# A change to a kernel

A Trainium2 kernel in raw Bass. Each change is traced through the code before it is run; then its result is given, and at the end why.

## The inputs

The reference program's inputs, by name, type and shape:

~~~text
L0_attn_x: float32 [8, 1024, 256]
L0_attn_ln_w: float32 [256]
L0_attn_ln_b: float32 [256]
L0_attn_Wq: float32 [256, 256]
L0_attn_bq: float32 [256]
L0_attn_Wk: float32 [256, 256]
L0_attn_bk: float32 [256]
L0_attn_Wv: float32 [256, 256]
L0_attn_bv: float32 [256]
L0_attn_Wo: float32 [256, 256]
L0_attn_bo: float32 [256]
L0_ffn_gate_w: float32 [256, 8]
L0_ffn_Wg: float32 [8, 256, 512]
L0_ffn_Wu: float32 [8, 256, 512]
L0_ffn_Wd: float32 [8, 512, 256]
~~~

## The kernel

This version passes the check below. Parts that the changes do not touch are left out, as marked.

~~~python
from contextlib import ExitStack
import concourse.bass as bass
import numpy as np
from concourse import mybir
ACT = mybir.ActivationFunctionType
ALU = mybir.AluOpType
AX_X = mybir.AxisListType.X
F32 = mybir.dt.float32
F32R = mybir.dt.float32r
BF16 = mybir.dt.bfloat16
U32 = mybir.dt.uint32
P = 128
LN_EPS = 1e-5
NHEAD = 16
NEXPERT = 8
DMA = 16
HPG = 4
KEYS_W = 32
NPART = 2
LANE = 64
LANES = P // LANE
NPAIR = HPG // LANES
RING = 3
PROBS = 3
KEPT = 3
SCORE_LIMIT = 78.0
VALUE_LIMIT = 20.0
class Tally:
    def __init__(self, sem, per):
        self.sem, self.per, self.base, self.count, self.limit = sem, per, 0, 0, per
    def start(self, n, spans=1):
        self.base, self.count, self.limit = n * self.per, 0, spans * self.per
    def mark(self, instruction):
        instruction.then_inc(self.sem, 1)
        self.count += 1
        assert self.count <= self.limit
# ... lines 37 to 39 left out
    def settle(self, eng, wait=None):
        if wait:
            wait(eng, self.sem, self.base + self.count)
        else:
            eng.wait_ge(self.sem, self.base + self.count)
    def end(self):
        assert self.count == self.limit, (self.count, self.limit)
def build(nc, x, ln_w, ln_b, wq_t, wk_t, wv_t, wo_t, bq, bk, bv, bo, gate_w, wg, wu, wd,
          cos, sin, ident, row0, heads, out):
    T, D = x.shape
    NB = 8
    S = T // NB
    TT = S // P
    DC = D // P
    HALF = S // 2
    HT = HALF // P
    HD = D // NHEAD
    HR = HD // 2
    NG = NHEAD // HPG
    KT = S // P
# ... lines 60 to 63 left out
    SCALE = float(HD) ** -0.5
    E = NEXPERT
    CAP = 2 * S // E
    BE = NB * E
    LISTS = 2 * BE
    F = wg.shape[2]
    FC = F // P
    q_dram = nc.dram_tensor("q_parts", (NB, NPART, 2, HR, NHEAD, S), F32).ap()
    k_dram = nc.dram_tensor("k_parts", (NB, NPART, 2, HR, NHEAD, S), F32).ap()
    shift_dram = nc.dram_tensor("shift_parts", (NB, NG, NPART, HPG * KT, P), F32).ap()
    o_dram = nc.dram_tensor("o_sums", (NB, 2, NG, HPG, 2, HD, HALF), F32).ap()
    rec_dram = nc.dram_tensor("den_recs", (NB, 2, NHEAD, HALF), F32).ap()
    xn_dram = nc.dram_tensor("xn_rows", (T, D), F32).ap()
    outer = ExitStack()
    with outer:
        def sem(name):
            return outer.enter_context(nc.semaphore(name))
        def keep(name, shape, dt):
            return outer.enter_context(nc.sbuf_tensor(name, shape, dt))
        ident_sb = keep("ident_sb", [P, P], F32)
        row0_sb = keep("row0_sb", [LISTS, 1], F32)
# ... lines 85 to 89 left out
def program(nc, ctx, g):
    (T, D, NB, S, TT, DC, HALF, HT, HD, HR, NG, KT, STEPS, ROWS, SHIFT, FULL, SCALE, E, CAP, BE, LISTS, F, FC) = (
        g[k] for k in "T D NB S TT DC HALF HT HD HR NG KT STEPS ROWS SHIFT FULL SCALE E CAP BE LISTS F FC".split())
# ... lines 93 to 96 left out
    UNITS = NB * HALVES // ST
# ... lines 98 to 100 left out
    x, out, q_dram, k_dram, shift_dram, o_dram, rec_dram, xn_dram = (
        g[k] for k in "x out q_dram k_dram shift_dram o_dram rec_dram xn_dram".split())
    ident_sb, row0_sb, affinity, top_gate, top_row = (
# ... lines 104 to 108 left out
    def sem(name):
        return ctx.enter_context(nc.semaphore(name))
    w_hi = [sb(f"w_hi{i}", [P, DC, D], F32R) for i in range(4)]
    w_lo = [sb(f"w_lo{i}", [P, DC, D], F32R) for i in range(4)]
    WQ, WK, WV, WO = range(4)
    cos_sb, sin_sb = sb("cos_sb", [P, S]), sb("sin_sb", [P, S])
    gate_sb = sb("gate_sb", [P, DC, KEYS_W])
    lnw_sb, lnb_sb = sb("lnw_sb", [P, DC]), sb("lnb_sb", [P, DC])
    bq_sb, bk_sb = sb("bq_sb", [P, 2]), sb("bk_sb", [P, 2])
    bv_sb, bo_sb = sb("bv_sb", [P, D]), sb("bo_sb", [P, D])
    minus_half = sb("minus_half", [P, HT])
    heads_sb, heads_bf = sb("heads_sb", [P, KEYS_W]), sb("heads_bf", [P, KEYS_W], BF16)
# ... lines 121 to 124 left out
    xin, xn, z = (sb(n, [P, HT, D]) for n in ("xin", "xn", "z"))
# ... lines 126 to 129 left out
    grown, offset = sb("grown", [P, KEPT, TT]), sb("offset", [P, KEPT, TT])
    xnT = sb("xnT", [P, DC, HALF])
    znT = sb("znT", [P, DC, HALF])
    zn_hi, zn_lo = sb("zn_hi", [P, DC, S], F32R), sb("zn_lo", [P, DC, S], F32R)
    lg_max, lg_sum, lg_rec = (sb(n, [P, HT]) for n in ("lg_max", "lg_sum", "lg_rec"))
    lg, lg_exp = sb("lg", [P, HT, E]), sb("lg_exp", [P, HT, E])
    qk = sb("qk", [P, 4, HALF])
    rot = sb("rot", [P, 4, HALF])
    square = [sb(f"square{i}", [P, HALF], BF16) for i in range(4)]
    parts = [sb(f"parts{i}", [P, NPART, 2, HALF], F32R) for i in range(2)]
    v_sb = sb("v_sb", [P, KT, D])
    q_stack = [sb(f"q_stack{i}", [P, NPAIR, S], F32R) for i in range(2)]
    k_stack = [sb(f"k_stack{i}", [P, NPAIR, S], F32R) for i in range(2)]
    v_ones = [sb(f"v_ones{i}", [P, KT, HPG, KEYS_W]) for i in range(2)]
# ... lines 144 to 148 left out
    num, rec = sb("num", [P, DC, HALF]), sb("rec", [P, DC, HALF])
# ... lines 150 to 186 left out
        sem(n) for n in ("row_cast", "row_added", "top_merged", "top_spread"))
    w_in, w_high, w_split = sem("w_in"), sem("w_high"), sem("w_split")
    rows_set = sem("rows_set")
    gathered = [sem(f"gathered{i}") for i in range(2)]
    scattered = [sem(f"scattered{i}") for i in range(UNITS)]
    xt_full, x_high, x_split = sem("xt_full"), sem("x_high"), sem("x_split")
# ... lines 193 to 199 stand in the diff
    stats1_done, stats2_done, rstd1_done, rstd2_done = (
# ... lines 201 to 209 stand in the diff
    stack_in = [sem(f"stack_in{i}") for i in range(2)]
    max_full, max_free, max_turned = sem("max_full"), sem("max_free"), sem("max_turned")
    shift_ready, shift_out, shift_in = sem("shift_ready"), sem("shift_out"), sem("shift_in")
# ... lines 213 to 219 left out
    dve_a = Tally(sem("dve_a"), 10)
    dve_b = Tally(sem("dve_b"), 2)
    dve_f = Tally(sem("dve_f"), 4)
    rotated, sq_ready, v_peaked, bound_ready = (sem(n) for n in ("rotated", "sq_ready", "v_peaked", "bound_ready"))
    dve_d = Tally(sem("dve_d"), 8)
    dve_t = Tally(sem("dve_t"), 3 * CAP // 8)
# ... lines 226 to 245 stand in the diff
    NFIRST, NNEXT = len(FIRST_JOBS), len(NEXT_JOBS) + len(PREV_JOBS)
    class Jobs:
        def __init__(self, base, by_cycle, order=None):
            self.base, self.by_cycle = base, by_cycle
            order = order or [by_cycle[c] for c in sorted(by_cycle)]
            self.offset = {job: i for i, job in enumerate(order)}
        def before(self, job):
            return self.base + self.offset[job]
        def done(self, job):
            return self.base + (self.offset[job] + 1)
        def drained(self, job):
# ... lines 257 to 269 stand in the diff
                    sum(by_act(other) == by_act(job) for other in FIRST_JOBS[:self.offset[job] + 1]))
    first_jobs = FirstJobs(0, None, FIRST_JOBS)
    NACT = sum(by_act(job) for job in FIRST_JOBS)
    last_jobs = jobs_of(NB - 1)
# ... lines 274 to 279 stand in the diff
    LOW_CYCLE = (28, 29, 30)
    END_BANKS = {("wo", q): (q // 2, q % 2) for q in range(QUARTERS)}
    ROUTER_CYCLE = (9, 19)
# ... lines 283 to 285 left out
    PARTS_DMA = 2 * DMA
    STACK_DMA = 4 * LANES * DMA
# ... lines 288 to 299 left out
    raw_weights = [probs[0][:, i, :].rearrange("p (c n) -> p c n", c=DC) for i in range(4)]
# ... lines 301 to 303 left out
    def hold(eng, s, value):
        need(eng, s, value)
        if not isinstance(value, int):
            eng.sem_inc(passed, 1)
# ... lines 308 to 311 left out
    def passes_on(eng, *counts):
        for s, n in counts:
            eng.sem_inc(s, n)
# ... lines 315 to 340 stand in the diff
                    sp.dma_start(q_stack[par][row:row + 2 * HD, :, cols].bitcast(F32),
                                 q_dram[b, :, :, :, heads, cols].rearrange("p a i h n -> (p a i) h n"))\
                      .then_inc(loaded, DMA)
                    sp.dma_start(q_stack[par][row + 2 * HD:row + 3 * HD, :, cols].bitcast(F32),
                                 q_dram[b, 0, :, :, heads, cols].rearrange("a i h n -> (a i) h n"))\
                      .then_inc(loaded, DMA)
                if 1 in which:
                    sp.dma_start(k_stack[par][row:row + HD, :, cols].bitcast(F32),
                                 k_dram[b, 0, :, :, heads, cols].rearrange("a i h n -> (a i) h n"))\
                      .then_inc(loaded, DMA)
                    sp.dma_start(k_stack[par][row + HD:row + 3 * HD, :, cols].bitcast(F32),
# ... lines 352 to 360 stand in the diff
                store_part(n, th, src)
        def shift_rows(b, hg, wide):
            u = b * NG + hg
            with sp.If(wide):
                hold(sp, shift_ready, u + 1)
# ... lines 366 to 374 left out
        def store_o(b, il):
            i = b * 2 * NG + il
            hold(sp, o_copied, i + 1)
            to, of = o_dram[b, il % 2, il // 2], o_sb[il % 2]
            sp.dma_start(to[:, 1, 0, :], of[HD:P:KEYS_W, :]).then_inc(o_out[il % 2], DMA)
            for j in range(HPG):
                sp.dma_start(to[j, 0, :, :], of[j * KEYS_W:j * KEYS_W + HD, :]).then_inc(o_out[il % 2], DMA)
# ... lines 382 to 395 left out
        def spread_rec(d, qh):
# ... lines 397 to 400 left out
            for c in range(DC):
                src = rec_dram[d, qh, c * HPC:(c + 1) * HPC].unsqueeze(1).to_broadcast([HPC, HD, HALF])
                sp.dma_start(rec[:, c, :], src).then_inc(sums_in, DMA)
# ... lines 404 to 411 left out
        def load_weights(e):
            for raw, dram in zip(w_raw, (wg, wu, wd)):
                sp.dma_start(raw, dram[e].rearrange("(c p) n -> p c n", p=P)).then_inc(w_in, DMA)
        def attend(b, nxt, prev):
# ... lines 416 to 436 left out
            else:
                sp.wait_ge(xn_out, 2 * DMA * NB)
                sp.wait_ge(side_free, jobs.base)
# ... lines 440 to 454 left out
            load_den(b, 0)
            load_num(b, 0)
            spread_rec(b, 0)
# ... lines 458 to 469 stand in the diff
        attend(NB - 1, None, NB - 2)
        store_o(NB - 1, 2 * NG - 1)
        load_den(NB - 1, 1)
# ... lines 473 to 479 left out
        for e in range(2, E):
            sp.wait_ge(w_split, WEIGHTS * e)
            load_weights(e)
# ... lines 483 to 494 stand in the diff
                           .rearrange("(t p) n -> p t n", p=P)).then_inc(x_in, DMA)
        def deviations(n, th):
            u = 2 * n + th
            pool_a.start(u)
            for stats_done, mv, ve, rstd, rstd_done in ((stats1_done, mv1, ve1, rstd1, rstd1_done),
                                                        (stats2_done, mv2, ve2, rstd2, rstd2_done)):
                hold(pool, stats_done, u + 1)
                pool_a.mark(pool.tensor_scalar(ve[:, :], mv[:, :, 1], LN_EPS, None, ALU.add))
                pool_a.settle(pool, hold)
                pool.tensor_tensor(rstd[:, :], ve[:, :], minus_half[:, :], ALU.pow).then_inc(rstd_done, 1)
            pool_a.end()
# ... lines 506 to 519 left out
        def gather(unit):
            e, bp, par = unit // UNITS, unit % UNITS, unit % 2
# ... lines 522 to 525 left out
            for t in range(ST):
                pool.indirect_dma_start(xs[par][:, t, :], None, xn_dram[:, :],
                                        bass.IndirectOffsetOnAxis(ap=rows_now[bp][:, t:t + 1], axis=0))\
                    .then_inc(gathered[par], DMA)
        def scatter(unit):
            e, bp, par = unit // UNITS, unit % UNITS, unit % 2
# ... lines 532 to 538 left out
        def attend(b, nxt, prev):
# ... lines 540 to 551 left out
            if nxt is not None:
                squares(nxt, 1)
                if nxt + 1 < NB:
# ... lines 555 to 566 stand in the diff
        for b in range(1, NB - 1):
            attend(b, b + 1, b - 1)
        attend(NB - 1, None, NB - 2)
        pool.wait_ge(xn_out, 2 * DMA * NB)
        pool.wait_ge(parts_ready, 2 * NB)
        pool.wait_ge(top_spread, 2)
        pool.wait_ge(side_free, last_jobs.done(("lists",)))
# ... lines 574 to 579 left out
        for bp in range(UNITS):
            pool.wait_ge(scattered[bp], ST * DMA * E)
    @block.scalar
    def _(act):
        def router(n, th):
            act.wait_ge(lg_ready, 2 * n + th + 1)
            act.activation(lg_exp[:, :, :], lg[:, :, :], ACT.Exp).then_inc(lg_exped, 1)
        def high_weights(e, m):
            act.wait_ge(w_in, WEIGHTS * DMA * (e + 1))
            act.copy(we_hi[e % 2][m], w_raw[m]).then_inc(w_high, 1)
        def turned(unit):
            for c in range(DC):
                act.wait_ge(xt_full, DC * unit + c + 1)
                act.copy(x_hi[:, c, :], xt_ps[c]).then_inc(x_high, 1)
        def high(unit, f):
            act.wait_ge(h_done, FC * unit + f + 1)
            act.copy(h_hi[:, f, :], h[f % 2]).then_inc(h_high, 1)
# ... lines 597 to 608 left out
        def attend(b, nxt, prev):
            for s in range(STEPS):
                at = b * STEPS + s
                need(act, pv_done, at - steps_since(s) + 1)
                for i in range(NPAIR):
                    p = NPAIR * s + i
                    act.wait_ge(qk_done, b * PAIRS + p + 1)
                    act.activation(probs[probs_of(s)][:, 2 * i:2 * i + 2, :], score[ring_of(p)][:, :, :], ACT.Exp,
                                   scale=SCALE).then_inc(exp_done, 1)
                for th in range(2):
                    if nxt is not None and s == 2 * ROUTER_CYCLE[th] + 1:
                        router(nxt, th)
                for m in range(WEIGHTS):
                    if nxt is None and s == 2 * WEIGHT_CYCLE[m] + 1:
# ... lines 623 to 663 stand in the diff
            attend(b, b + 1, b - 1)
        attend(NB - 1, None, NB - 2)
        act.wait_ge(parts_out, NB * 2 * PARTS_DMA)
# ... lines 667 to 671 left out
    def _(pe):
        def PASSES(w):
            return (w_hi[w], zn_hi), (w_lo[w], zn_hi), (w_hi[w], zn_lo)
        def turn_half(bank, n, src, ready, th, c):
            pe.wait_ge(ready, 2 * n + th + 1)
# ... lines 677 to 679 left out
        def logits(bank, jobs, th):
            pe.wait_ge(*jobs.drained(("x", th, DC - 1)))
# ... lines 682 to 686 left out
        def project(bank, n, th, k):
            w, a = ((WQ, 0), (WQ, 1), (WK, 0), (WK, 1))[k]
            pe.wait_ge(zn_ready, 2 * n + th + 1)
# ... lines 690 to 694 left out
        def project_v(bank, n, pair):
            pe.wait_ge(zn_ready, 2 * n + 2)
            for t2 in range(2):
                t = 2 * pair + t2
                for i, (wt, zt) in enumerate(PASSES(WV)):
                    for c in range(DC):
                        last = pe.matmul(bank[:, t2 * D:(t2 + 1) * D], zt[:, c, t * P:(t + 1) * P], wt[:, c, :],
                                         start=i == 0 and c == 0, stop=i == 2 and c == DC - 1)
# ... lines 703 to 709 stand in the diff
                for a in range(2):
                    last = pe.matmul(bank[s * KEYS_W:(s + 1) * KEYS_W, :], heads_bf[:, :], square[2 * s + a][:, :],
                                     start=a == 0, stop=a == 1)
            return last
        def turn_peaks(bank, n):
            pe.wait_ge(v_peaked, n + 1)
            if n == 0:
                pe.wait_ge(*first_jobs.drained(("square", 1)))
# ... lines 718 to 742 left out
        def run_job(jobs, job, n, d, bank):
            kind, args = job[0], job[1:]
            if kind in "xz":
                src, ready = (xn, xn_ready) if kind == "x" else (z, z_ready)
                if n == 0 and args[0] == 1:
                    src = late_xn if kind == "x" else late_z
# ... lines 749 to 765 left out
            last.then_inc(side_full, 1)
        def maxima(b, hg, at):
            u, n = b * NG + hg, HPG * KT
            par = hg % 2
# ... lines 770 to 780 left out
            pe.wait_ge(max_free, u * n + n)
            pe.transpose(score[0][0:n, 0, 0:P], row_max[:, :], ident_sb[:, :]).then_inc(max_turned, 1)
            pe.wait_ge(shift_in, (u + 1) * SHIFT_DMA)
# ... lines 784 to 789 stand in the diff
                for w in range(LANES):
                    rows = slice(w * LANE, w * LANE + FULL)
                    last = pe.matmul(score[ring_of(p)][:, w, :], k_stack[par][rows, i, kt * P:(kt + 1) * P],
                                     q_stack[par][rows, i, qh * HALF:(qh + 1) * HALF],
                                     start=True, stop=True)
                last.then_inc(qk_done, 1)
        def weigh(b, s):
            par, kt = (s // (2 * KT)) % 2, s % KT
            if kt == 0:
                need(pe, o_copied, b * 2 * NG + s // KT)
            if s % (2 * KT) == 0:
                pe.wait_ge(v_ones_ready, b * NG + (s // (2 * KT) + 1))
# ... lines 802 to 806 left out
        def attend(b, nxt, prev):
            wide = scores_wide(pe, b)
            jobs = jobs_of(b)
            for c in range(CYCLES):
                if c % KT == 0:
# ... lines 812 to 819 stand in the diff
                scores(b, 2 * c)
                for s in (2 * c - 2, 2 * c - 1):
                    if s >= 0:
                        weigh(b, s)
                    elif prev is not None:
                        weigh(prev, STEPS + s)
                scores(b, 2 * c + 1)
                if c in jobs.by_cycle:
                    job = jobs.by_cycle[c]
# ... lines 829 to 843 stand in the diff
        for b in range(1, NB - 1):
            attend(b, b + 1, b - 1)
        attend(NB - 1, None, NB - 2)
        def turn(unit):
            pe.wait_ge(gathered[unit % 2], ST * DMA * (unit // 2 + 1))
            for c in range(DC):
                need(pe, x_split, DC * unit + c - 1)
                if unit in (2, 3):
                    pe.wait_ge(side_free, end_jobs.done(("wo", 2 * (unit - 2) + c)))
# ... lines 853 to 888 left out
        for unit in range(E * UNITS):
# ... lines 890 to 894 left out
            if unit == 0:
                pe.wait_ge(o_copied, NB * 2 * NG)
                pe.wait_ge(side_free, end_jobs.base)
# ... lines 898 to 903 left out
    def _(dve):
        def stats_of(n, src, mv, done):
# ... lines 906 to 911 left out
            last.then_inc(done, 1)
        def scaled(to, src, mv, rstd, ready=None):
            for t in range(HT):
                last = dve.tensor_scalar(to[:, t, :], src[:, t, :], mv[:, t, 0:1], rstd[:, t:t + 1],
                                         ALU.subtract, ALU.mult)
            last.then_inc(ready, 1)
        def norm1(n, th):
            u = 2 * n + th
            dve_n.start(u)
# ... lines 921 to 928 stand in the diff
            dve.wait_ge(rstd1_done, u + 1)
            kept = (slice(None), n % KEPT, slice(th * HT, (th + 1) * HT))
            dve.tensor_scalar(grown[kept], rstd1[:, :], 1.0, None, ALU.add)
            dve.scalar_tensor_tensor(offset[kept], mv1[:, :, 0], -1.0, rstd1[:, :], ALU.mult, ALU.mult)
            if u > 1:
                dve.wait_ge(xn_out, DMA * u)
            to, of = (late_xn, late_x) if u == 1 else (xn, xin)
            scaled(to, of, mv1, rstd1, xn_ready)
            dve.wait_ge(xn_ready, u + 1)
            stats_of(n, to, mv2, stats2_done)
            dve_n.end()
        def norm3(n, th):
            dve.wait_ge(rstd2_done, 2 * n + th + 1)
            if n == 0 and th == 1:
                scaled(late_z, late_xn, mv2, rstd2, z_ready)
            else:
                scaled(z, xn, mv2, rstd2, z_ready)
        def turned_x(bank, th, c):
            dve.tensor_copy(xnT[:, c, :], bank[:, :]).then_inc(side_free, 1)
        def turned_z(bank, n, th, c, drained):
            if c == 0:
                need(dve, lg_ready, 2 * n + th)
            dve.tensor_scalar(znT[:, c, :], bank[:, :], lnw_sb[:, c:c + 1], lnb_sb[:, c:c + 1],
# ... lines 952 to 967 stand in the diff
            dve.transpose(turned, bank[:, 0:P]).then_inc(side_free, 1)
            dve.wait_ge(*jobs_drained(n, ("logits", th)))
            view = turned.rearrange("p (s e) -> p s e", e=KEYS_W)[:, :, 0:E]
            dve_a.mark(dve.tensor_reduce(lg_max[:, :], view, AX_X, ALU.max))
            dve_a.settle(dve)
            dve.tensor_tensor(lg[:, :, :], view, lg_max[:, :].unsqueeze(2).to_broadcast([P, HT, E]),
                              ALU.subtract).then_inc(lg_ready, 1)
# ... lines 975 to 985 left out
        def biased(bank, k):
            bias = (bq_sb, bk_sb)[k // 2]
            dve.tensor_scalar(qk[:, k, :], bank[:, :], bias[:, k % 2:k % 2 + 1], None, ALU.add)\
               .then_inc(side_free, 1)
        def products(jobs, th, s):
            cols = slice(th * HALF, (th + 1) * HALF)
            dve.wait_ge(*jobs.drained(("qk", th, 2 * s + 1)))
            a, b = qk[:, 2 * s, :], qk[:, 2 * s + 1, :]
# ... lines 994 to 999 stand in the diff
            last = dve.tensor_tensor(qk[:, 2 * s + 1, :], rot[:, 2, :], rot[:, 3, :], ALU.add)
            if s == 1:
                last.then_inc(rotated, 1)
            elif n == 0:
                last.then_inc(half_turned, 1)
            else:
                dve_a.mark(last)
        def norm_peaks(bank, th):
            dve.tensor_reduce(peaks[0:2 * KEYS_W, th:th + 1], bank[0:2 * KEYS_W, :], AX_X, ALU.max)\
               .then_inc(side_free, 1)
        def value_peak(jobs):
            dve.wait_ge(*jobs.drained(("v", KT // 2 - 1)))
            dve.tensor_reduce(peaks[:, 2:3], v_sb[:, :, :].rearrange("p t d -> p (t d)"), AX_X,
                              ALU.max, apply_absolute_value=True).then_inc(v_peaked, 1)
        def limits(bank, n):
# ... lines 1015 to 1018 left out
            dve.tensor_scalar(terms[:, KEYS_W + P:KEYS_W + 2 * P], bank[0:1, 3 * P:4 * P], -LIMIT / VALUE_LIMIT, None,
                              ALU.mult).then_inc(side_free, 1)
# ... lines 1021 to 1023 left out
            to = bound[:, n:n + 1] if isinstance(n, int) else bound[:, bass.ds(n, 1)]
# ... lines 1025 to 1030 left out
        def split(n, th, s):
            u = 2 * n + th
            if s == 0:
                dve.wait_ge(parts_out, u * PARTS_DMA)
                dve_a.settle(dve)
            else:
                dve.wait_ge(rotated, u + 1)
            to, of = parts[s], qk[:, 2 * s:2 * s + 2, :]
            dve_a.mark(dve.tensor_copy(to[:, 0, :, :], of))
            dve_a.settle(dve)
            last = dve.tensor_tensor(to[:, 1, :, :], of, to[:, 0, :, :], ALU.subtract)
            if s == 0:
                dve_a.mark(last)
            else:
# ... lines 1045 to 1051 stand in the diff
            if pair == 0:
                need(dve, v_ones_ready, NG * n)
            for t in range(2):
                last = dve.tensor_tensor(v_sb[:, 2 * pair + t, :], bank[:, t * D:(t + 1) * D], bv_sb[:, :], ALU.add)
            last.then_inc(side_free, 1)
# ... lines 1057 to 1059 left out
        def add_base(bank, d, quarter):
# ... lines 1061 to 1064 left out
            last.then_inc(side_free, 1)
        def affinities_in(bank):
            blocks = P // KEYS_W
            dve.tensor_copy(top_scores.rearrange("l (t s r) -> l t s r", t=blocks, s=HT),
                            bank[0:LISTS, :].rearrange("l (s t r) -> l t s r", s=HT, t=blocks)).then_inc(side_free, 1)
        def order_lists():
# ... lines 1071 to 1077 left out
            dve.tensor_scalar(row_f[own, :], row_f[own, :], row0_sb[own, :], None, ALU.add).then_inc(row_added, 1)
            dve.tensor_scalar(row_f[other, :], row_f[other, :], row0_sb[other, :], float(HALF), ALU.add, ALU.add)\
               .then_inc(row_added, 1)
        def merge_lists(bank):
# ... lines 1082 to 1087 left out
            dve.tensor_tensor(gates_all.rearrange("p e b h -> p h b e"),
                              first_wins.rearrange("p h (b e) -> p h b e", e=E),
                              gates_of[1].rearrange("p h (b e) -> p h b e", e=E), ALU.max).then_inc(top_spread, 1)
            dve.tensor_tensor(first_wins, first_wins, gates_of[1], ALU.is_ge)
            dve.tensor_tensor(first_rows, first_rows, rows_of[1], ALU.subtract).then_inc(top_merged, 1)
            dve.wait_ge(top_merged, 3)
            dve.tensor_tensor(first_rows, first_rows, first_wins, ALU.mult).then_inc(top_merged, 1)
# ... lines 1095 to 1110 left out
        def expert_unit(unit):
            e, bp, par = unit // UNITS, unit % UNITS, unit % 2
# ... lines 1113 to 1138 left out
        def take(jobs, job, n, d, bank):
            kind, args = job[0], job[1:]
            dve.wait_ge(side_full, jobs.done(job))
            if kind == "x":
                turned_x(bank, *args)
            elif kind == "z":
                turned_z(bank, n, *args, jobs.drained(job))
            elif kind == "logits":
                logits(bank, n, *args)
            elif kind == "qk":
                biased(bank, args[1])
            elif kind == "square":
                norm_peaks(bank, *args)
            elif kind == "v":
                values(bank, n, *args)
            elif kind == "peak":
                limits(bank, n)
            elif kind == "wo":
                add_base(bank, d, *args)
            elif kind == "lists":
                merge_lists(bank)
            else:
                affinities_in(bank)
# ... lines 1162 to 1169 left out
        def quarter_split(d, quarter):
            cols = slice(quarter % 2 * 2 * P, (quarter % 2 + 1) * 2 * P)
# ... lines 1172 to 1214 left out
        def attend(b, nxt, prev):
            wide = scores_wide(dve, b)
            jobs = jobs_of(b)
            for c in range(CYCLES):
                if c % KT == 0:
                    with dve.If(wide):
                        maxima(b, c // KT)
                    with dve.Else():
                        passes_on(dve, (max_free, HPG * KT), (dve_b.sem, dve_b.per), (shift_ready, 1))
# ... lines 1224 to 1265 left out
                if c in jobs.by_cycle:
                    take(jobs, jobs.by_cycle[c], nxt, prev, side[:, :])
                if nxt is None and c in LOW_CYCLE:
# ... lines 1269 to 1328 stand in the diff
        attend(NB - 1, None, NB - 2)
        copy_o(NB - 1, 2 * NG - 1)
        turned(0)
        for unit in range(E * UNITS):
            expert_unit(unit)
def kernel(**inputs):
# ... lines 1335 to 1338 left out
    NB, S, D = x.shape
    HD = D // NHEAD
# ... lines 1341 to 1361 left out
    args = {k: nc.dram_tensor(f"in_{k}", v.shape, mybir.dt.from_np(v.dtype), kind="ExternalInput").ap()
# ... lines 1363 to 1367 left out
~~~

## The check

Each version is built for the chip and then run in the instruction-level simulator with its race detector on. The run must end, and the outputs must be finite and agree with the reference within bounds. A version can fail by a data race, a semaphore race, a deadlock, NaN or inf, wrong values, a read of memory that it has not written, or a refusal by the build. The simulator fills memory that was never written with NaN and refuses most reads of bytes that still belong to an earlier tile.

## Change 1, to the kernel above

~~~diff
--- before.py
+++ after.py
@@ -193,7 +193,7 @@
     gate_full, up_full, silu_done, h_done, h_high, h_split = (
         sem(n) for n in ("gate_full", "up_full", "silu_done", "h_done", "h_high", "h_split"))
     down_full, y_scaled = sem("down_full"), sem("y_scaled")
-    const_in, weights_in = sem("const_in"), sem("weights_in")
+    const_in, table_in, weights_in = sem("const_in"), sem("table_in"), sem("weights_in")
     ones_set, zeros_set, heads_set, passed = sem("ones_set"), sem("zeros_set"), sem("heads_set"), sem("passed")
     const_set, weights_split, weights_high = sem("const_set"), sem("weights_split"), sem("weights_high")
     x_in, xn_out = sem("x_in"), sem("xn_out")
@@ -201,9 +201,12 @@
         sem(n) for n in ("stats1_done", "stats2_done", "rstd1_done", "rstd2_done"))
     xn_ready, z_ready = sem("xn_ready"), sem("z_ready")
     side_full, side_free, act_free = sem("side_full"), sem("side_free"), sem("act_free")
-    square_set, gate_cleared, lg_ready = sem("square_set"), sem("gate_cleared"), sem("lg_ready")
+    gate_cleared, lg_ready = sem("gate_cleared"), sem("lg_ready")
     zn_high, parts_high, half_turned = sem("zn_high"), sem("parts_high"), sem("half_turned")
     late_x_in, q_ready, early_in = sem("late_x_in"), sem("q_ready"), sem("early_in")
+    late_in = [sem(n) for n in ("late_q_in", "late_k_in")]
+    part_out = [sem(n) for n in ("q_part_out", "k_part_out")]
+    qk_copied, first_x_in = sem("qk_copied"), sem("first_x_in")
     zn_ready, lg_exped, aff_done = sem("zn_ready"), sem("lg_exped"), sem("aff_done")
     parts_ready, parts_out = sem("parts_ready"), sem("parts_out")
     v_ones_ready = sem("v_ones_ready")
@@ -226,20 +229,21 @@
     pool_a = Tally(sem("pool_a"), 2)
     HPC = P // HD
     QUARTERS = S // (2 * P)
-    CONSTS = 13
+    CONSTS, TABLES = 9, 4
     CYCLES, PAIRS = STEPS // 2, STEPS * NPAIR
     GROUP_PAIRS = PAIRS // NG
     EXTRA_STEP = 51
     assert EXTRA_STEP % 3 == 0 and (STEPS - 1 - EXTRA_STEP) % 3 == 0 and (PAIRS - 2) % RING == 0
     FIRST_JOBS = (("x", 0, 0), ("x", 0, 1), ("z", 0, 0), ("z", 0, 1), ("logits", 0), ("qk", 0, 0), ("qk", 0, 1),
-                  ("x", 1, 0), ("x", 1, 1), ("z", 1, 0), ("z", 1, 1), ("qk", 0, 2), ("qk", 0, 3), ("logits", 1),
-                  ("square", 0), ("v", 0), ("v", 1), ("v", 2), ("v", 3),
-                  ("qk", 1, 0), ("qk", 1, 1), ("qk", 1, 2), ("qk", 1, 3), ("square", 1), ("peak",))
+                  ("x", 1, 0), ("x", 1, 1), ("z", 1, 0), ("z", 1, 1), ("qk", 0, 2), ("qk", 0, 3), ("qk", 1, 2),
+                  ("square", 0), ("qk", 1, 3), ("qk", 1, 0), ("qk", 1, 1), ("v", 0), ("v", 1), ("v", 2), ("v", 3),
+                  ("square", 1), ("logits", 1), ("peak",))
     NEXT_JOBS = {2: ("x", 0, 0), 3: ("x", 0, 1), 4: ("z", 0, 0), 5: ("z", 0, 1), 6: ("logits", 0),
                  7: ("qk", 0, 0), 8: ("qk", 0, 1), 10: ("qk", 0, 2), 11: ("x", 1, 0), 12: ("qk", 0, 3),
                  13: ("x", 1, 1), 14: ("z", 1, 0), 16: ("z", 1, 1), 17: ("logits", 1), 18: ("square", 0),
                  19: ("qk", 1, 0), 20: ("qk", 1, 1), 21: ("qk", 1, 2), 22: ("qk", 1, 3),
                  24: ("v", 0), 25: ("v", 1), 26: ("v", 2), 27: ("v", 3), 28: ("square", 1), 29: ("peak",)}
+    SECOND_JOBS = {c + (c < 9): job for c, job in NEXT_JOBS.items()}
     PREV_JOBS = {9: ("wo", 0), 15: ("wo", 1), 23: ("wo", 2), 30: ("wo", 3)}
     LAST_JOBS = {0: ("top",), 9: ("wo", 0), 15: ("wo", 1), 23: ("wo", 2), 27: ("lists",), 30: ("wo", 3)}
     END_JOBS = (("wo", 0), ("wo", 1), ("wo", 2), ("wo", 3))
@@ -257,13 +261,13 @@
             return side_free, self.done(job)
     def jobs_of(b):
         if isinstance(b, int) and b == 0:
-            return Jobs(NFIRST, NEXT_JOBS)
+            return Jobs(NFIRST, SECOND_JOBS)
         base = b * NNEXT + (NFIRST + len(NEXT_JOBS) - NNEXT)
         if isinstance(b, int) and b == NB - 1:
             return Jobs(base, LAST_JOBS)
         return Jobs(base, {**NEXT_JOBS, **PREV_JOBS})
     def by_act(job):
-        return job[0] in ("x", "qk")
+        return job[0] in ("x", "z", "qk")
     class FirstJobs(Jobs):
         def drained(self, job):
             return ((side_free, act_free)[by_act(job)],
@@ -274,6 +278,8 @@
     end_jobs = Jobs(last_jobs.base + len(LAST_JOBS), None, END_JOBS)
     def jobs_drained(n, job):
         return (first_jobs if n == 0 else jobs_of(n - 1)).drained(job)
+    def first_raw(th, k):
+        return qk[:, k, :] if th == 0 else (rec, num)[k // 2][:, k % 2, :]
     FIRST_BANKS = tuple(score[i][:, w, :] for i in range(RING) for w in range(2)) + (o_ps[:, :], side[:, :])
     WEIGHT_CYCLE = (20, 21, 22)
     LISTS_CYCLE = 25
@@ -315,26 +321,28 @@
     block = ctx.enter_context(nc.Block())
     @block.sync
     def _(sp):
-        consts = ((ident_sb[:, :], g["ident"]), (row0_sb[0:BE, :], g["row0"]), (row0_sb[BE:LISTS, :], g["row0"]),
-                  (cos_sb[:, :], g["cos"]), (sin_sb[:, :], g["sin"]),
-                  (heads_sb[:, :], g["heads"]),
+        consts = ((ident_sb[:, :], g["ident"]),
                   (lnw_sb[:, :], g["ln_w"]),
                   (lnb_sb[:, :], g["ln_b"]),
+                  (gate_sb[:, :, 0:E], g["gate_w"].rearrange("(c p) e -> p c e", p=P)),
                   (bq_sb[:, :], g["bq"]),
                   (bk_sb[:, :], g["bk"]),
+                  (heads_sb[:, :], g["heads"]),
+                  (row0_sb[0:BE, :], g["row0"]), (row0_sb[BE:LISTS, :], g["row0"]))
+        tables = ((cos_sb[:, :], g["cos"]), (sin_sb[:, :], g["sin"]),
                   (bv_sb[:, :], g["bv"].partition_broadcast(P)),
-                  (bo_sb[:, :], g["bo"].partition_broadcast(P)),
-                  (gate_sb[:, :, 0:E], g["gate_w"].rearrange("(c p) e -> p c e", p=P)))
-        assert len(consts) == CONSTS
-        for i, name in enumerate(("wq_t", "wk_t", "wv_t", "wo_t")):
-            sp.dma_start(raw_weights[i], g[name].rearrange("(c p) n -> p c n", p=P)).then_inc(weights_in, DMA)
+                  (bo_sb[:, :], g["bo"].partition_broadcast(P)))
+        assert len(consts) == CONSTS and len(tables) == TABLES
+        sp.dma_start(xin[:, :, :], x[0:HALF, :].rearrange("(t p) n -> p t n", p=P)).then_inc(first_x_in, DMA)
         sp.wait_ge(gate_cleared, 1)
         for to, of in consts:
             sp.dma_start(to, of).then_inc(const_in, DMA)
+        for to, of in tables:
+            sp.dma_start(to, of).then_inc(table_in, DMA)
         def load_stack(b, hg, th=None, which=(0, 1)):
             par = hg % 2
             cols = slice(0, S) if th is None else slice(th * HALF, (th + 1) * HALF)
-            loaded = early_in if th == 0 else stack_in[par]
+            loaded = stack_in[par] if th is None else early_in if th == 0 else late_in[which[0]]
             for w in range(LANES):
                 heads, row = slice(hg * HPG + w, (hg + 1) * HPG, LANES), w * LANE
                 if 0 in which:
@@ -352,9 +360,9 @@
                                  k_dram[b, :, :, :, heads, cols].rearrange("p a i h n -> (p a i) h n"))\
                       .then_inc(loaded, DMA)
         def store_part(n, th, src):
-            dram = (q_dram, k_dram)[src]
+            dram, landed = (q_dram, k_dram)[src], part_out[src] if n == 0 else parts_out
             sp.dma_start(dram[n, :, :, :, :, th * HALF:(th + 1) * HALF].rearrange("p a i h n -> (i h) (p a) n"),
-                         parts[src][:, :, :, :].bitcast(F32).rearrange("k p a n -> k (p a) n")).then_inc(parts_out, DMA)
+                         parts[src][:, :, :, :].bitcast(F32).rearrange("k p a n -> k (p a) n")).then_inc(landed, DMA)
         def store_parts(n, th):
             hold(sp, parts_ready, 2 * n + th + 1)
             for src in range(2):
@@ -458,12 +466,18 @@
             if prev is not None:
                 store_y(prev, 1, jobs)
         sp.wait_ge(ones_set, 4)
-        for th in range(2):
-            for src, ready in enumerate((q_ready, parts_ready)):
-                sp.wait_ge(ready, th + 1)
-                store_part(0, th, src)
-                sp.wait_ge(parts_out, th * PARTS_DMA + (src + 1) * DMA)
-                load_stack(0, 0, th, (src,))
+        for src, ready in enumerate((q_ready, parts_ready)):
+            sp.wait_ge(ready, 1)
+            store_part(0, 0, src)
+        for src in range(2):
+            sp.wait_ge(part_out[src], DMA)
+            load_stack(0, 0, 0, (src,))
+        for src, ready in ((1, parts_ready), (0, q_ready)):
+            sp.wait_ge(ready, 2)
+            store_part(0, 1, src)
+            sp.wait_ge(part_out[src], 2 * DMA)
+            load_stack(0, 0, 1, (src,))
+        passes_on(sp, (parts_out, 2 * PARTS_DMA))
         attend(0, 1, None)
         for b in range(1, NB - 1):
             attend(b, b + 1, b - 1)
@@ -483,12 +497,10 @@
         hold(sp, y_out, 2 * DMA * NB)
     @block.gpsimd
     def _(pool):
-        pool.dma_start(xin[:, :, :], x[0:HALF, :].rearrange("(t p) n -> p t n", p=P)).then_inc(x_in, DMA)
+        pool.memset(gate_sb[:, :, :], 0.0).then_inc(gate_cleared, 1)
         pool.dma_start(late_x, x[HALF:S, :].rearrange("(t p) n -> p t n", p=P)).then_inc(late_x_in, DMA)
-        pool.memset(gate_sb[:, :, :], 0.0).then_inc(gate_cleared, 1)
         pool.memset(minus_half[:, :], -0.5).then_inc(const_set, 1)
-        for i in range(2):
-            pool.memset(v_ones[i][:, :, :, :], 1.0).then_inc(const_set, 1)
+        pool.memset(k_stack[1][:, :, :].bitcast(F32), 1.0).then_inc(ones_set, 1)
         def load_x(n, th):
             hold(pool, xn_ready, 2 * n + th)
             pool.dma_start(xin[:, :, :], x[bass.ds(n * S + th * HALF, HALF), :]
@@ -555,12 +567,16 @@
                     load_x(nxt + 1, 0)
                 hold(pool, side_free, jobs_of(b).done(("v", KT // 2 - 1)))
                 set_v(nxt, 0)
-        hold(pool, const_set, 3)
+        hold(pool, const_set, 1)
         deviations(0, 0)
+        deviations(0, 1)
         store_xn(0, 0)
-        deviations(0, 1)
+        pool.memset(q_stack[1][:, :, :].bitcast(F32), 0.0).then_inc(ones_set, 1)
+        for i in range(2):
+            pool.memset(v_ones[i][:, :, :, :], 1.0).then_inc(const_set, 1)
         store_xn(0, 1)
         load_x(1, 0)
+        hold(pool, const_set, 3)
         hold(pool, *first_jobs.drained(("v", KT // 2 - 1)))
         set_v(0, 0)
         attend(0, 1, None)
@@ -623,41 +639,50 @@
                         act.wait_ge(side_free, last_jobs.base)
                         high_weights(0, m)
         def first_high(th, s):
-            if th == 1 and s == 0:
-                act.wait_ge(parts_out, PARTS_DMA)
+            if th == 1:
+                act.wait_ge(part_out[s], DMA)
             act.wait_ge((half_turned, rotated)[s], th + 1)
             act.copy(parts[s][:, 0, :, :], qk[:, 2 * s:2 * s + 2, :]).then_inc(parts_high, 1)
+        def first_turned(bank, job):
+            kind, th, c = job
+            if kind == "x":
+                act.copy(xnT[:, c, :], bank).then_inc(act_free, 1)
+            else:
+                if th == 1 and c == 0:
+                    router(0, 0)
+                act.activation(znT[:, c, :], bank, ACT.Identity, bias=lnb_sb[:, c:c + 1], scale=lnw_sb[:, c:c + 1])\
+                   .then_inc(act_free, 1)
+                if c == DC - 1:
+                    act.wait_ge(*first_jobs.drained(job))
+                    act.copy(zn_hi[:, :, th * HALF:(th + 1) * HALF], znT[:, :, :]).then_inc(zn_high, 1)
+        def first_qk(bank, th, k):
+            bias = (bq_sb, bk_sb)[k // 2][:, k % 2:k % 2 + 1]
+            act.activation(first_raw(th, k), bank, ACT.Identity, bias=bias).then_inc(qk_copied, 1)
+            if (th, k) == (1, 2):
+                act.wait_ge(side_full, first_jobs.done(("square", 0)))
+            act.activation(square[k][:, :], bank, ACT.Square, bias=bias).then_inc(act_free, 1)
+        for i, name in enumerate(("wq_t", "wk_t", "wv_t", "wo_t")):
+            act.dma_start(raw_weights[i], g[name].rearrange("(c p) n -> p c n", p=P)).then_inc(weights_in, DMA)
         act.wait_ge(weights_in, 4 * DMA)
         for i in range(4):
             act.copy(w_hi[i][:, :, :], raw_weights[i]).then_inc(weights_high, 1)
         act.wait_ge(const_in, CONSTS * DMA)
         for job in FIRST_JOBS:
+            if not by_act(job):
+                continue
             bank = FIRST_BANKS[first_jobs.offset[job] % len(FIRST_BANKS)]
-            if by_act(job):
-                act.wait_ge(side_full, first_jobs.done(job))
-            if job[0] == "x":
-                act.copy(xnT[:, job[2], :], bank).then_inc(act_free, 1)
-            elif job[0] == "z" and job[2] == DC - 1:
-                cols = slice(job[1] * HALF, (job[1] + 1) * HALF)
-                act.wait_ge(*first_jobs.drained(job))
-                act.copy(zn_hi[:, :, cols], znT[:, :, :]).then_inc(zn_high, 1)
-            elif job[0] == "qk":
-                k, bias = job[2], (bq_sb, bk_sb)[job[2] // 2][:, job[2] % 2:job[2] % 2 + 1]
-                if job[1] == 1 and k == 0:
-                    act.wait_ge(parts_ready, 1)
-                    act.wait_ge(side_full, first_jobs.done(("square", 0)))
-                act.activation(square[k][:, :], bank, ACT.Square, bias=bias).then_inc(square_set, 1)
-                act.activation(qk[:, k, :], bank, ACT.Identity, bias=bias).then_inc(act_free, 1)
-                if job == ("qk", 0, 3):
-                    first_high(0, 0)
-            elif job == ("square", 0):
+            act.wait_ge(side_full, first_jobs.done(job))
+            if job[0] == "qk":
+                first_qk(bank, *job[1:])
+            else:
+                first_turned(bank, job)
+            if job == ("z", 1, DC - 1):
+                first_high(0, 0)
+            elif job == ("qk", 1, 3):
                 first_high(0, 1)
-            elif job == ("square", 1):
-                first_high(1, 0)
-                first_high(1, 1)
-            elif job[0] == "logits":
-                router(0, job[1])
-        act.wait_ge(weights_split, 1)
+        first_high(1, 1)
+        router(0, 1)
+        act.wait_ge(weights_split, 2)
         act.wait_ge(xn_out, 2 * DMA)
         attend(0, 1, None)
         for b in range(1, NB - 1):
@@ -703,7 +728,7 @@
             return last
         def head_norms(bank, n, th):
             if n == 0:
-                pe.wait_ge(square_set, 4 * th + 4)
+                pe.wait_ge(*first_jobs.drained(("qk", th, (3, 1)[th])))
             else:
                 pe.wait_ge(sq_ready, 2 * (n - 1) + th + 1)
             for s in range(2):
@@ -784,6 +809,10 @@
         def scores(b, s):
             hg, qh, kt = s // (2 * KT), (s // KT) % 2, s % KT
             par = hg % 2
+            if b == 0 and s == KT // 2:
+                pe.wait_ge(late_in[1], STACK_DMA // 2)
+            elif b == 0 and s == KT:
+                pe.wait_ge(late_in[0], STACK_DMA // 2)
             for i in range(NPAIR):
                 p = NPAIR * s + i
                 need(pe, exp_done, b * PAIRS + (p - pairs_since(p) + 1))
@@ -812,8 +841,12 @@
                     hg = c // KT
                     if b == 0 and hg == 0:
                         pe.wait_ge(early_in, STACK_DMA)
-                    pe.wait_ge(stack_in[hg % 2], (b * (NG // 2) + hg // 2 + 1) * STACK_DMA)
+                    else:
+                        pe.wait_ge(stack_in[hg % 2], (b * (NG // 2) + hg // 2 + hg % 2) * STACK_DMA)
                     with pe.If(wide):
+                        if b == 0 and hg == 0:
+                            pe.wait_ge(late_in[1], STACK_DMA // 2)
+                            pe.wait_ge(late_in[0], STACK_DMA // 2)
                         maxima(b, hg, b * STEPS + 2 * c)
                     with pe.Else():
                         passes_on(pe, (max_full, HPG * KT), (max_turned, 1))
@@ -829,15 +862,16 @@
                     pe.wait_ge(side_free, jobs.before(job))
                     run_job(jobs, job, nxt, prev, side[:, :])
         pe.wait_ge(const_in, CONSTS * DMA)
-        pe.wait_ge(const_set, 3)
-        pe.wait_ge(ones_set, 4)
-        pe.wait_ge(heads_set, 1)
         pe.wait_ge(zeros_set, 2)
         for k, job in enumerate(FIRST_JOBS):
             if k >= len(FIRST_BANKS):
                 pe.wait_ge(*first_jobs.drained(FIRST_JOBS[k - len(FIRST_BANKS)]))
             if job == ("qk", 0, 0):
                 pe.wait_ge(weights_split, 1)
+            elif job == ("v", 0):
+                pe.wait_ge(weights_split, 2)
+            elif job == ("square", 0):
+                pe.wait_ge(heads_set, 1)
             run_job(first_jobs, job, 0, None, FIRST_BANKS[k % len(FIRST_BANKS)])
         pe.wait_ge(side_free, NFIRST)
         attend(0, 1, None)
@@ -921,8 +955,10 @@
             if u == 1:
                 dve.wait_ge(late_x_in, DMA)
                 dve.wait_ge(stats2_done, 1)
+            elif u == 0:
+                dve.wait_ge(first_x_in, DMA)
             else:
-                dve.wait_ge(x_in, DMA * max(u, 1))
+                dve.wait_ge(x_in, DMA * (u - 1))
             stats_of(n, late_x if u == 1 else xin, mv1, stats1_done)
         def norm2(n, th):
             u = 2 * n + th
@@ -952,16 +988,15 @@
                               ALU.mult, ALU.add).then_inc(side_free, 1)
             if c == DC - 1:
                 cols = slice(th * HALF, (th + 1) * HALF)
-                if n > 0:
-                    dve_a.start(2 * n + th)
-                if n == 0:
-                    dve.wait_ge(zn_high, th + 1)
-                else:
-                    dve.wait_ge(*drained)
-                    dve_a.mark(dve.tensor_copy(zn_hi[:, :, cols], znT[:, :, :]))
-                    dve_a.settle(dve)
-                dve.tensor_tensor(zn_lo[:, :, cols], znT[:, :, :], zn_hi[:, :, cols], ALU.subtract)\
-                   .then_inc(zn_ready, 1)
+                dve_a.start(2 * n + th)
+                dve.wait_ge(*drained)
+                dve_a.mark(dve.tensor_copy(zn_hi[:, :, cols], znT[:, :, :]))
+                dve_a.settle(dve)
+                low_z(th)
+        def low_z(th):
+            cols = slice(th * HALF, (th + 1) * HALF)
+            dve.tensor_tensor(zn_lo[:, :, cols], znT[:, :, :], zn_hi[:, :, cols], ALU.subtract)\
+               .then_inc(zn_ready, 1)
         def logits(bank, n, th):
             dve.wait_ge(zn_ready, 2 * n + th + 1)
             turned = znT[:, 0, 0:P]
@@ -994,6 +1029,16 @@
             for i, (v, tab) in enumerate(((a, cos_sb), (b, sin_sb), (a, sin_sb), (b, cos_sb))):
                 last = dve.tensor_tensor(rot[:, i, :], v, tab[:, cols], ALU.mult)
             dve_a.mark(last)
+        def first_products(th, s):
+            cols = slice(th * HALF, (th + 1) * HALF)
+            copied = {(0, 0): 0, (0, 1): 2, (1, 1): 4, (1, 0): 6}[th, s]
+            a, b = first_raw(th, 2 * s), first_raw(th, 2 * s + 1)
+            dve.wait_ge(qk_copied, copied + 1)
+            dve.tensor_tensor(rot[:, 0, :], a, cos_sb[:, cols], ALU.mult)
+            dve.tensor_tensor(rot[:, 2, :], a, sin_sb[:, cols], ALU.mult)
+            dve.wait_ge(qk_copied, copied + 2)
+            dve.tensor_tensor(rot[:, 1, :], b, sin_sb[:, cols], ALU.mult)
+            dve_a.mark(dve.tensor_tensor(rot[:, 3, :], b, cos_sb[:, cols], ALU.mult))
         def rotary(s, n=None):
             dve_a.settle(dve)
             dve.tensor_tensor(qk[:, 2 * s, :], rot[:, 0, :], rot[:, 1, :], ALU.subtract)
@@ -1045,7 +1090,13 @@
                 last.then_inc(parts_ready, 1)
                 dve_a.end()
         def first_low(th, s):
-            dve.wait_ge(parts_high, 2 * th + s + 1)
+            if (th, s) == (1, 0):
+                dve.wait_ge(part_out[0], DMA)
+                dve.wait_ge(half_turned, 2)
+                dve_a.mark(dve.tensor_copy(parts[0][:, 0, :, :], qk[:, 0:2, :]))
+                dve_a.settle(dve)
+            else:
+                dve.wait_ge(parts_high, th + s + 1)
             dve.tensor_tensor(parts[s][:, 1, :, :], qk[:, 2 * s:2 * s + 2, :], parts[s][:, 0, :, :], ALU.subtract)\
                .then_inc((q_ready, parts_ready)[s], 1)
         def values(bank, n, pair):
@@ -1269,60 +1320,68 @@
                     if c == LOW_CYCLE[0]:
                         dve.wait_ge(parts_out, NB * 2 * PARTS_DMA)
                     low_weights(0, LOW_CYCLE.index(c))
-        for i in range(2):
-            dve.memset(k_stack[i][:, :, :].bitcast(F32), 1.0).then_inc(ones_set, 1)
-            dve.memset(q_stack[i][:, :, :].bitcast(F32), 0.0).then_inc(ones_set, 1)
         dve.memset(peaks[:, :], 0.0).then_inc(zeros_set, 1)
         dve.memset(terms[:, :], 0.0).then_inc(zeros_set, 1)
+        dve.memset(k_stack[0][:, :, :].bitcast(F32), 1.0).then_inc(ones_set, 1)
+        dve.memset(q_stack[0][:, :, :].bitcast(F32), 0.0).then_inc(ones_set, 1)
+        def first(*job):
+            take(first_jobs, job, 0, None, FIRST_BANKS[first_jobs.offset[job] % len(FIRST_BANKS)])
+        def first_weights(pair):
+            dve.wait_ge(weights_high, 2 * pair + 2)
+            for i in range(2 * pair, 2 * pair + 2):
+                last = dve.tensor_tensor(w_lo[i][:, :, :], raw_weights[i], w_hi[i][:, :, :], ALU.subtract)
+            last.then_inc(weights_split, 1)
+        def first_low_z(th):
+            dve.wait_ge(zn_high, th + 1)
+            low_z(th)
         norm1(0, 0)
         norm2(0, 0)
         norm1(0, 1)
+        norm3(0, 0)
+        first_weights(0)
+        norm2(0, 1)
+        dve.wait_ge(zeros_set, 2)
+        dve_a.start(0, 2)
+        first_low_z(0)
+        first_weights(1)
+        norm3(0, 1)
         dve.wait_ge(const_in, CONSTS * DMA)
         dve.tensor_copy(heads_bf[:, :], heads_sb[:, :]).then_inc(heads_set, 1)
-        dve.wait_ge(zeros_set, 2)
-        dve_a.start(0, 2)
-        norm3(0, 0)
-        dve.wait_ge(weights_high, 4)
-        for i in range(4):
-            last = dve.tensor_tensor(w_lo[i][:, :, :], raw_weights[i], w_hi[i][:, :, :], ALU.subtract)
-        last.then_inc(weights_split, 1)
-        def first(*job):
-            take(first_jobs, job, 0, None, FIRST_BANKS[first_jobs.offset[job] % len(FIRST_BANKS)])
-        first("z", 0, 0)
-        first("z", 0, 1)
-        norm2(0, 1)
         first("logits", 0)
-        norm3(0, 1)
-        first("z", 1, 0)
-        first("z", 1, 1)
-        products(first_jobs, 0, 0)
+        dve.wait_ge(table_in, TABLES * DMA)
+        first_products(0, 0)
         rotary(0, 0)
         affinities(0, 0)
-        first("logits", 1)
+        first_low_z(1)
+        first_low(0, 0)
         dve.wait_ge(half_turned, 1)
-        products(first_jobs, 0, 1)
-        first_low(0, 0)
+        first_products(0, 1)
         rotary(1, 0)
         first("square", 0)
+        dve.wait_ge(rotated, 1)
+        first_products(1, 1)
+        first_low(0, 1)
+        dve.wait_ge(parts_ready, 1)
+        rotary(1, 0)
         first("v", 0)
-        first_low(0, 1)
-        for pair in range(1, KT // 2):
-            first("v", pair)
-        products(first_jobs, 1, 0)
+        first("v", 1)
+        first_low(1, 1)
+        first("v", 2)
+        first("v", 3)
+        value_peak(first_jobs)
+        first("square", 1)
+        first("logits", 1)
+        first("peak")
+        dve.wait_ge(act_free, NACT)
+        passes_on(dve, (side_free, NACT))
+        dve.wait_ge(rotated, 2)
+        first_products(1, 0)
+        dve.wait_ge(q_ready, 1)
         rotary(0, 0)
-        dve.wait_ge(half_turned, 2)
-        products(first_jobs, 1, 1)
         first_low(1, 0)
-        rotary(1, 0)
-        value_peak(first_jobs)
-        first_low(1, 1)
         affinities(0, 1)
-        first("square", 1)
-        first("peak")
         dve_a.skip(dve, 2 * dve_a.per - dve_a.count)
         dve_a.end()
-        dve.wait_ge(act_free, NACT)
-        passes_on(dve, (side_free, NACT))
         attend(0, 1, None)
         for b in range(1, NB - 1):
             attend(b, b + 1, b - 1)
~~~

### Trace

1. Hunks in order.
 - Semaphores: adds `table_in`, `late_in`, `part_out`, `qk_copied`, `first_x_in`; drops `square_set`.
 - Counts and jobs: CONSTS is 9 and TABLES 4. FIRST_JOBS is reordered. SECOND_JOBS moves the b=0 cycles below 9 by one. `by_act` now includes "z". `first_raw` uses `rec`/`num` for th 1.
 - sync: first x into `xin`, the consts/tables split, `load_stack`, `store_part`, the reordered first stores, and `passes_on(sp, (parts_out, 2 * PARTS_DMA))`.
 - gpsimd: `k_stack[1]` and `q_stack[1]` memsets, late `v_ones` memsets, `deviations(0, 1)` ahead of `store_xn(0, 0)`.
 - scalar: weight DMAs, `first_turned`, `first_qk`, `first_high`.
 - tensor: `late_in` waits, new `stack_in` counts, fewer start waits.
 - vector: `x_in` counts, `low_z`, `first_products`, `first_low`, new prologue order.

2. Job counts. FIRST_JOBS holds 4 x, 4 z, 2 logits, 8 qk, 2 square, 4 v and 1 peak, so 25. NACT = 16, leaving 9 for the vector engine. Their list order is logits0, square0, v0..v3, square1, logits1, peak, and the vector prologue calls `first` in that order. So `drained` counts on `side_free` (1..9) and on `act_free` (scalar walks the list in order) are right. `passes_on(dve, (side_free, NACT))` raises 9 to 25 after `act_free` reaches 16, which meets `pe.wait_ge(side_free, NFIRST)`.

3. Bank reuse over eight banks. Job 8 (x,1,1) waits for job 0; job 12 (qk,0,3) waits for logits0, `side_free` 1; job 14 (square,0) waits for (qk,0,1); job 22 (square,1) waits for `side_free` 2; job 24 (peak) waits for (qk,1,0). Can PE and scalar block each other at (qk,1,2), job 13? Scalar waits there for `side_full` 15, which square0 sets. Square0 needs `heads_set`, `act_free` of (qk,0,3) and the bank of job 6, none of which needs job 13 freed. No cycle. All `square[k]` rewrites follow that wait, and `head_norms(1)` waits on (qk,1,1), the last of the four in the new order.

4. `znT`. Vector `logits` uses `znT[:, 0, 0:P]` as scratch, and scalar now writes `znT`. At (z,1,0) scalar runs `router(0, 0)`, waiting `lg_ready` 1, set after the scratch reads. `low_z(0)` ends before, since `logits` waits `zn_ready` 1. For logits1, `zn_ready` 2 follows both the scalar copy and `low_z(1)`. Is `lg_ready` 1 reachable? The vector engine needs z_ready 2, const_in and PE job 4, all earlier. `xnT` for th 1 is written after `side_full` of job 7, behind logits0 on PE, whose matmuls complete in order by the Trainium skill's TensorE page. Closed.

5. Rotary, th 0. `qk_copied` runs (0,0)=1, (0,1)=2, (0,2)=3, (0,3)=4, (1,2)=5, (1,3)=6, (1,0)=7, (1,1)=8; the bases 0, 2, 4, 6 agree. `rot` is rewritten by (0,1) after `half_turned` 1, by (1,1) after `rotated` 1, by (1,0) after `rotated` 2. The vector engine page says a same-engine read-after-write needs a semaphore. `rotary` settles `dve_a`, and `first_low(0, 0)` reads `qk[:, 0:2]` after `parts_high` 1, which came behind `half_turned` 1. Closed.

6. Rotary, th 1. Raw values sit in `num` and `rec`, not in `qk`, so scalar may copy early. `rotary(1, 0)` rewrites `qk[:, 2:4]` after `parts_ready` 1, which follows `first_high(0, 1)` through `parts_high` 2. `rotary(0, 0)` rewrites `qk[:, 0:2]` after `q_ready` 1. `first_high(1, 1)` waits `part_out[1]` 16 and gives `parts_high` 3; `first_low(1, 1)` waits 1+1+1 = 3. `first_low(1, 0)` waits `part_out[0]` 16 and `half_turned` 2, then copies, marks, settles and subtracts. Could sync load `num`/`rec` over unread values? It enters `attend` only after `q_ready` 2, behind those reads.

7. Stores and semaphore sharing. The DMA page warns that two in-flight DMAs on one semaphore can meet a partial wait. Each `part_out[src]` gets its second store only after `parts_ready` 2 or `q_ready` 2, and those follow the waits for 16 on scalar and vector. No mixing. `early_in` gets 64 for q and 64 for k and is waited only at STACK_DMA = 128; each `late_in` gets 64 = STACK_DMA // 2. `parts_out` rises by 64 from sync after both parts reached 32, so `split(1, 0, 0)` finds 2 * PARTS_DMA = 64.

8. Stacks on PE. Even hg waits b*2 + hg//2: (0,2) is 1 and (1,0) is 2, since the first load no longer counts on `stack_in[0]`. Odd hg is unchanged. Scores at s = KT//2 begin the late keys and wait `late_in[1]`; s = KT begins the late queries and waits `late_in[0]`. The wide branch reads everything and waits both. PE dropped `ones_set` 4, but every stack load is issued after sync's `ones_set` 4 (two vector, two gpsimd memsets), so the load semaphores carry it. `v_ones` is guarded by `const_set` 3 before `set_v` and by `v_ones_ready` on PE.

9. Deadlock around sync: `ones_set` 4 needs the memset after `store_xn(0, 0)`. `deviations(0, 1)` now precedes it and needs `stats2_done` 2, from `norm2(0, 1)`. That stands before `first_low_z(0)` on vector and needs only `weights_high` 2 and gpsimd's rstd. No cycle through sync. `rstd1` is rewritten after `stats1_done` 2, behind `norm2(0, 0)`; `rstd2` after `stats2_done` 2, behind `norm3(0, 0)`. The lines of `store_xn` are left out.

10. Weights. `weights_split` 1 covers WQ, WK before (qk,0,0); 2 covers WV before (v,0), and scalar waits 2 before exponentials overwrite `probs[0]`. `x_in` now starts with `load_x(1, 0)`, so u = 2 waits 16: right. Cos, sin and bv are read after `table_in` 64. Bias and ln weights on scalar come after `const_in` 144. Each is under the right name.

11. `dve_a`: start(0, 2) gives limit 20, and no mark comes before it because the first "z" jobs leave `take`. Marks are two logits, four products, one `first_low`, the affinities, then `skip`. No overflow is visible.

12. SECOND_JOBS: cycles 2..8 become 3..9; cycle 9 was a `wo` slot, absent for b = 0, so no key collides. Logits land at 7, before the router at cycle 9. Could vector call `products(jobs, 0, 0)` in cycle 9 ahead of `take` and wait on its own (qk,0,1)? Those calls are left out, so this stays open as the only residue of this hunk.

13. Weighing. Every visible new access has its wait. The riskiest is `num`/`rec` as scratch and `parts[0]` rewritten on vector, closed by sync's `sp.wait_ge(ready, 2)` and by `dve.wait_ge(part_out[0], DMA)`. The unseen cycle numbers for b = 0 leave a modest deadlock risk. The forecast is a pass.

Verdict before the run: it passes the check (chance of passing: 77 in 100).

### Result

The version passed the check. It also gave the right result on a Trainium2 chip.

## Why change 1 passed

A near version deadlocked:

~~~text
DeadlockException: Deadlock detected!
simulate(): machine quiescent with 18 timeline(s) still parked — deadlock:
  core 0 I-1515: parked on SemWait { wait: SyncWait { sync_type: semaphore, id: 144, ant_name: Some("side_free"), wait_mode: sem_ge_imm, wait_value: Some(6), wait_reg: None }, receive_overhead_ns: 35 }
  core 0 I-21817: parked on SemWait { wait: SyncWait { sync_type: semaphore, id: 149, ant_name: Some("parts_high"), wait_mode: sem_ge_imm, wait_value: Some(4), wait_reg: None }, receive_overhead_ns: 7 }
[cut]
~~~

From that version to this one:

~~~diff
--- before.py
+++ after.py
@@ -1097,5 +1097,5 @@
                 dve_a.settle(dve)
             else:
-                dve.wait_ge(parts_high, 2 * th + s + 1)
+                dve.wait_ge(parts_high, th + s + 1)
             dve.tensor_tensor(parts[s][:, 1, :, :], qk[:, 2 * s:2 * s + 2, :], parts[s][:, 0, :, :], ALU.subtract)\
                .then_inc((q_ready, parts_ready)[s], 1)
~~~

The easiest place to break was the count on `parts_high`. Scalar now raises it only three times: `first_high(0, 0)`, `first_high(0, 1)` and `first_high(1, 1)`. The copy for half 1 of q moved to vector, inside `first_low(1, 0)`, and marks `dve_a` but does not raise `parts_high`. The remaining waits must therefore be 1, 2 and 3, and `dve.wait_ge(parts_high, th + s + 1)` gives exactly those for (0,0), (0,1) and (1,1).

The near version kept `2 * th + s + 1`. That agrees for half 0 but asks for 4 at (1,1). The message shows `parts_high` parked with `wait_value: Some(4)`, which the third and last increment cannot meet.

Vector stops there with `side_free` at 4, from logits 0, square 0, v 0 and v 1. The other printed wait, `side_free` at 6, is the drain of v 3. It is likely Pool's `hold(pool, *first_jobs.drained(("v", KT // 2 - 1)))`; the message names no engine.

The deciding rule is in the code: a wait value cannot exceed the sum of the increments to its semaphore. The message confirms it.

The trace in hindsight. The forecast was right. Step 6 decided it: it took `parts_high` to 3 and evaluated the wait as "1+1+1 = 3"; step 13 nevertheless ranked other accesses as riskiest.

Step 9 is false in "needs only `weights_high` 2 and gpsimd's rstd": `norm1`, ahead of `norm2(0, 1)`, also waits for `first_x_in`, `late_x_in` and `stats2_done` 1. These add no cycle.

Step 4 is false in "The vector engine needs z_ready 2": vector raises `z_ready` in `norm3(0, 1)`; its wait there is `rstd2_done` 2.

The pass settles step 12's doubt about the unseen b = 0 cycles for the simulator. The lines of `store_xn` (step 9) and the affinities' marks (step 11) were left out.

To carry over. When a change moves one producer of a counted semaphore to another engine, recount every remaining increment and evaluate the wait formula for each call that still reaches it, the last one above all.
